# A change to a kernel

A Trainium2 kernel in Tile for eight cores. Each change is traced through the code before it is run; then its result is given, and at the end why.

## The inputs

From the reference program:

~~~python
kernel_name = 'mk_decoder_preln_d1_seqx_r4_79855b'
~~~

The reference program's inputs, by name, type and shape, before any split over the cores:

~~~text
x: bfloat16 [16, 128, 256]
ctx_1024: bfloat16 [16, 128, 256]
L0_attn_Wq: bfloat16 [256, 1024]
L0_attn_Wk: bfloat16 [256, 1024]
L0_attn_Wv: bfloat16 [256, 1024]
L0_attn_Wg: bfloat16 [256, 1024]
L0_attn_Wo: bfloat16 [1024, 256]
L0_xattn_W: bfloat16 [256, 256]
L0_ffn_gate_w: bfloat16 [8, 256]
L0_ffn_down_w: bfloat16 [8, 64, 256]
L0_ffn_down_b: bfloat16 [8, 64]
L0_ffn_up_w: bfloat16 [8, 256, 64]
L0_ffn_up_b: bfloat16 [8, 256]
~~~

## The kernel

This version passes the check below.

~~~python
import numpy as np
from concourse import bass, mybir
from concourse.libnrt import PhysicalAddress, get_dma_mask_from_physical, logical_to_physical_core_id
F32 = mybir.dt.float32
BF16 = mybir.dt.bfloat16
ACT = mybir.ActivationFunctionType
ALU = mybir.AluOpType
AX = mybir.AxisListType
CORES = ("core_a", "core_b", "hbm")
T = 128
D = 256
H = 8
E = 8
NB = 2
WARM = 8
LEVELS = [1, 2, 4, 8, 16, 32, 64]
ORDER = """
G01 G10 SIG01 SIG10 G00 K01 SIG00 K00 KE01 T0_2 G11 KE00 Q01 SIG11 UK01 Q00 KO0 SQk0 QE01 K10 T0_4 QE00 Q11 KE10 T0_8
UQ00 PNk0 SQq0 D0 T0_16 T1_2 S00 T0_32 DE0 T1_4 Q10 QE11 UQ01 PNq0 E00 SQL QE10 T1_8 S01 K11 T1_16 UQ02 PV00 UQ10 NSq0
NSk0 KE11 NRq0 XWt UK02 DQ0 SQk1 KO1 E01 NRk0 S02 UK11 T1_32 D1 VE00 E02 PNk1 UQ03 S10 DE1 PV11 UK03 UQ11 NSk1 XWe E10
S11 NRk1 SQq1 M0 E11 UK12 S03 ME0 UQ12 PNq1 VE11 UK04 S12 E03 M1 UQ04 UQ13 E12 NSq1 S04 UK13 EXL PV10 NRq1 E04 DQ1
UK05 UQ05 S13 PV01 SP03 E13 VE10 UK14 SP01 S05 UQ14 SP02 GWt UK06 UQ06 S14 E501 E500 SP00 UQ15 VE01 S06 E14 UK15 SP13
E600 SP12 S15 SP10 E601 SP11 O00 UK16 E511 UQ16 O01 E510 OE00 ME1 S16 GWe OE01 WO00 E610 E611 O10 WO01 OE10 O11 XB0
ST0 WO10 X10 MV0 OE11 TP0 VX0 WO11 RS0 TE0 PS0 SWAP BI0 XB1 ST1 X11 TP1 KW MV1 NM0 VX1 TE1 NB0 RS1 AL0 PS1 NM1 TA0 KW
RU0 NB1 AE0 AL1 XO0 X20 GEL TA1 KW RU1 AE1 S30 XO1 KW KW KW KW KW KW KW M30 X21 V30 S31 R30 M31 V31 N30 R31 TN0 KW NE0
N31 PG0 PH0 LG0 NH0 MM0 TU0 TN1 KW KW LF0 HG0 DN0 CH0 RD0 NE1 WP0 BI1 ET0 R80 H02 H03 H01 PG1 T10 PH1 WB0 H00 LG1 NH1
MM1 TR0 TU1 PF0 KW KW KW KW LF1 HG1 DN1 CH1 RD1 WP1 MI0 SEND0 H10 R81 H12 H11 ET1 H13 WB1 T11 PF1 TR1 MI1 SEND1
"""
ON_POOL = "T0_2 T0_4 T0_8 T0_16 T0_32 UK03 UQ05 UQ06 T1_4 T1_8 T1_16 UK11 UQ13 H03 SP01 SP02 SP12 SP13".split()
ON_ACT = "KE00 KE01 KE10 KE11 QE11 SQk0 SQq0 E501 SP00 SP03 VE00 VE01 SQk1 SQq1 E510 E610 E511 SP10 SP11 VE10 VE11 XWe ME0 ME1 SQL XB0 X10 TE0 AE0 H00 H02 XB1 X11 TE1 H10 H12".split()
def input_shard_spec():
    return {"x": (CORES, None, None), "ctx_1024": (CORES, None, None)}
def _consts():
    ident = np.eye(128, dtype=np.float32)
    p = np.arange(128)
    diag = (p[:, None] % 32 == np.arange(32)[None, :]).astype(np.float32)
    masks = []
    for h in LEVELS[:5]:
        tcomp = np.array([t for t in range(32) if (t // h) % 2 == 1])
        masks.append(((p[:, None] % 32) // h == tcomp[None, :] // h - 1).astype(np.float32))
    cf = np.zeros((128, 8), np.float32)
    cf[:8, :8] = np.eye(8)
    import ml_dtypes
    cb = np.concatenate([ident, diag] + masks, axis=1).astype(ml_dtypes.bfloat16)
    cm = (np.eye(256) - 1.0 / 256).reshape(2, 128, 256).transpose(1, 0, 2).reshape(128, 512)
    ind = np.repeat(np.eye(4), 128, axis=1)
    return cb, cf, cm.astype(ml_dtypes.bfloat16), ind.astype(ml_dtypes.bfloat16)
def kernel(tc, ins, outs):
    nc = tc.nc
    V, S, P, G, SY = nc.vector, nc.scalar, nc.tensor, nc.gpsimd, nc.sync
    out = outs[0]
    cb_np, cf_np, cm_np, ind_np = _consts()
    cb_d = nc.inline_tensor(cb_np, name="cbconst")
    cf_d = nc.inline_tensor(cf_np, name="cfconst")
    cm_d = nc.inline_tensor(cm_np, name="cmconst")
    ind_d = nc.inline_tensor(ind_np, name="indconst")
    import contextlib
    with contextlib.ExitStack() as ctx:
        sb = ctx.enter_context(tc.sbuf_pool(name="sb", bufs=1))
        wk = ctx.enter_context(tc.sbuf_pool(name="wk", bufs=2))
        pp = ctx.enter_context(tc.psum_pool(name="pp", bufs=2))
        pl = ctx.enter_context(tc.psum_pool(name="pl", bufs=2))
        po_ctx = tc.psum_pool(name="po", bufs=2)
        pools = {"o": po_ctx.__enter__()}
        def ps(pool, shape, dt=F32, name="t"):
            return pool.tile(shape, dt, name=name, tag="x")
        x_sb = sb.tile([128, NB, D], BF16, name="x_sb")
        for b in range(NB):
            SY.dma_start(out=x_sb[:, b], in_=ins["x"][b])
        cb = sb.tile([128, cb_np.shape[1]], BF16, name="cb")
        SY.dma_start(out=cb[:], in_=cb_d[:, :])
        cf = sb.tile([128, cf_np.shape[1]], F32, name="cf")
        W = {}
        for n in ("Wg", "Wk", "Wq", "Wv"):
            W[n] = sb.tile([128, 2, H * 128], BF16, name=n)
            SY.dma_start(out=W[n][:], in_=ins["L0_attn_" + n].rearrange("(c p) n -> p c n", p=128))
        ctxT = sb.tile([128, 2, NB, 128], BF16, name="ctxT")
        SY.dma_start_transpose(out=ctxT[:].rearrange("p a b t -> p a (b t)"), in_=ins["ctx_1024"].rearrange("b t d -> (b t) d"))
        cm = sb.tile([128, 2, D], BF16, name="cm")
        SY.dma_start(out=cm[:], in_=cm_d[:, :].rearrange("p (c s) -> p c s", c=2))
        xw_sb = sb.tile([128, 2, D], BF16, name="xw_sb")
        SY.dma_start(out=xw_sb[:], in_=ins["L0_xattn_W"].rearrange("(c p) d -> p c d", p=128))
        Wo = sb.tile([128, H, D], BF16, name="Wo")
        SY.dma_start(out=Wo[:], in_=ins["L0_attn_Wo"].rearrange("(h p) d -> p h d", p=128))
        uw = sb.tile([128, 2, E, 64], BF16, name="uw")
        for c in range(2):
            SY.dma_start(out=uw[:, c], in_=ins["L0_ffn_up_w"][:, c * 128 : (c + 1) * 128, :].rearrange("e p c -> p e c"))
        dwT = sb.tile([128, 2, 4, 128], BF16, name="dwT")
        SY.dma_start_transpose(out=dwT[:].rearrange("p a i c -> p a (i c)"), in_=ins["L0_ffn_down_w"].rearrange("e c d -> (e c) d"))
        ctx_sb = sb.tile([128, NB, D], BF16, name="ctx_sb")
        SY.dma_start(out=ctx_sb[:], in_=ins["ctx_1024"].rearrange("b t d -> t b d"))
        gw = sb.tile([8, D], BF16, name="gw")
        SY.dma_start(out=gw[:], in_=ins["L0_ffn_gate_w"][:, :])
        SY.dma_start(out=cf[:], in_=cf_d[:, :])
        db = sb.tile([4, 128], BF16, name="db")
        SY.dma_start(out=db[:], in_=ins["L0_ffn_down_b"].rearrange("(i e) c -> i (e c)", e=2))
        ind = sb.tile([4, 512], BF16, name="ind")
        SY.dma_start(out=ind[:], in_=ind_d[:, :])
        ub = sb.tile([128, D], BF16, name="ub")
        G.memset(ub[:], 0.0)
        SY.dma_start(out=ub[0:8, :], in_=ins["L0_ffn_up_b"][:, :])
        uwT = sb.tile([128, 4, D], BF16, name="uwT")
        for c in range(2):
            SY.dma_start_transpose(out=uwT[:, :, c * 128 : c * 128 + 128], in_=uw[:, c].rearrange("p e c -> p (e c)"))
        ident = cb[:, 0:128]
        dmask = cb[:, 128:160]
        mask = lambda i: cb[:, 160 + 16 * i : 176 + 16 * i].bitcast(mybir.dt.uint16)
        eye8 = cf[:, 0:8]
        ones_b = sb.tile([128, 1], BF16, name="ones_b")
        G.memset(ones_b[:], 1.0)
        mean_f = sb.tile([128, 1], F32, name="mean_f")
        G.memset(mean_f[:], 1.0 / 128)
        eps = sb.tile([128, 1], F32, name="eps")
        G.memset(eps[:], 1e-5)
        tiny = sb.tile([128, 8], F32, name="tiny")
        G.memset(tiny[:], 1e-8)
        mhalf = sb.tile([128, 8], F32, name="mhalf")
        G.memset(mhalf[:], -0.5)
        every = sb.tile([128, NB, 8, D], BF16, name="every")
        mine = [sb.tile([128, D], BF16, name=f"mine{b}") for b in range(NB)]
        wz = sb.tile([128, 512], BF16, name="wz")
        xwT = sb.tile([128, 2, 2, 128], BF16, name="xwT")
        gwT = sb.tile([128, 2, 8], BF16, name="gwT")
        M = sb.tile([128, 2, NB * 128], BF16, name="M")
        B = []
        for b in range(NB):
            d = {}
            for n in ("qT", "qP", "kT", "kP", "aB", "sqk", "sqq"):
                d[n] = sb.tile([128, 2, 128, 4], BF16, name=f"{n}{b}")
            d["vS"] = sb.tile([128, H, 128], BF16, name=f"vS{b}")
            d["sml"] = sb.tile([128, H, 32], BF16, name=f"sml{b}")
            d["A"] = sb.tile([128, H, 128], BF16, name=f"A{b}")
            d["oT"] = sb.tile([128, H, 128], BF16, name=f"oT{b}")
            d["xnT"] = sb.tile([128, 2, 128], BF16, name=f"xnT{b}")
            d["rq"] = sb.tile([128, H, 128], BF16, name=f"rq{b}")
            d["rqd"] = nc.dram_tensor(f"rqd{b}", [H, 128], BF16)
            d["x1"] = sb.tile([128, D], F32, name=f"x1_{b}")
            d["x1b"] = sb.tile([128, D], BF16, name=f"x1b_{b}")
            d["x2"] = sb.tile([128, D], F32, name=f"x2_{b}")
            d["lg"] = sb.tile([128, 16], F32, name=f"lg{b}")
            d["mm"] = sb.tile([128, 14], F32, name=f"mm{b}")
            n = 128
            d["Tb"] = {1: d["aB"]}
            for h in (2, 4, 8, 16, 32):
                n //= 2
                d["Tb"][h] = sb.tile([128, 2, n, 4], BF16, name=f"tb{b}_{h}")
            B.append(d)
        def keep_warm(n=1):
            for _ in range(n):
                p = ps(pp, [128, 512], F32, "pwarm")
                P.matmul(p[:], wz[:, 0:128], wz[:], start=True, stop=True)
        def small(shape, dt, name, b=0):
            return sb.tile(shape, dt, name=f"{name}_{b}")
        def stats(src, b, tag):
            st = small([128, 6], F32, "st" + tag, b)
            V.bn_stats(st[:], src)
            mv = small([128, 2], F32, "mv" + tag, b)
            V.bn_aggr(mv[:], st[:])
            return mv
        def rstd_act(mv, b, tag):
            sd = small([128, 1], F32, "sd" + tag, b)
            S.activation(sd[:], mv[:, 1:2], ACT.Sqrt, bias=eps[:])
            rs = small([128, 1], F32, "rs" + tag, b)
            V.reciprocal(rs[:], sd[:])
            return rs
        def tp2(src):
            pt = ps(pp, [128, 2, 128], BF16, "pt")
            for c in range(2):
                P.transpose(pt[:, c, :], src[:, c * 128 : (c + 1) * 128], ident)
            return pt
        def gather(cc, b):
            for arm in tc.SwitchCoreId([mybir.EngineType.Pool], n=512):
                rank = arm.logical % 8
                phys = [logical_to_physical_core_id(arm.logical - rank + r, arm.node_id_4, trn_type="TRN2") for r in range(8)]
                masks = [get_dma_mask_from_physical(p, phys[0]) for p in phys]
                root = PhysicalAddress.from_phys(phys[0])
                cc.remote_dma(every[:, b, rank], mine[b][:], remote_sem=cc.sems[b], pid=root.pnc, routing_id=root.rid, dma_engine_mask=masks[rank])
                if rank == 0:
                    cc.wait_inc(cc.sems[b], sum(m.bit_count() for m in masks), acquire=[every[:, b]])
        STEP = {}
        def on(name):
            return G if name in ON_POOL else S if name in ON_ACT else V
        def copy_on(name, o, i):
            (S.copy if name in ON_ACT else on(name).tensor_copy)(o, i)
        def step(name):
            def deco(f):
                STEP[name] = f
                return f
            return deco
        def make(b):
            d = B[b]
            def proj(hq, wname, tag):
                p = (pp if tag == "x" else pools["o"]).tile([128, 4, 128], F32, name="pj", tag=tag)
                for hi in range(4):
                    h = hq * 4 + hi
                    for c in range(2):
                        P.matmul(p[:, hi, :], W[wname][:, c, h * 128 : (h + 1) * 128], d["xnT"][:, c, :], start=(c == 0), stop=(c == 1))
                return p[:].rearrange("p i t -> p t i")
            for hq in range(2):
                @step(f"G{b}{hq}")
                def _(hq=hq):
                    d[f"G{hq}"] = proj(hq, "Wg", "x")
                @step(f"SIG{b}{hq}")
                def _(hq=hq):
                    S.activation(d["aB"][:, hq], d[f"G{hq}"], ACT.Sigmoid)
                @step(f"K{b}{hq}")
                def _(hq=hq):
                    d[f"K{hq}"] = proj(hq, "Wk", "x0")
                @step(f"KE{b}{hq}")
                def _(hq=hq):
                    copy_on(f"KE{b}{hq}", d["kT"][:, hq], d[f"K{hq}"])
                @step(f"Q{b}{hq}")
                def _(hq=hq):
                    d[f"Q{hq}"] = proj(hq, "Wq", "x1")
                @step(f"QE{b}{hq}")
                def _(hq=hq):
                    copy_on(f"QE{b}{hq}", d["qT"][:, hq], d[f"Q{hq}"])
                @step(f"PV{b}{hq}")
                def _(n=hq):
                    p = d[f"pv{n}"] = pools["o"].tile([128, 4, 128], F32, name="pv", tag=f"x{n}")
                    for c in range(2):
                        P.matmul(p[:].rearrange("p h d -> p (h d)"), d["xnT"][:, c, :], W["Wv"][:, c, n * 512 : (n + 1) * 512], start=(c == 0), stop=(c == 1))
                @step(f"VE{b}{hq}")
                def _(n=hq, name=f"VE{b}{hq}"):
                    if name in ON_ACT:
                        for hi in range(4):
                            hh = n * 4 + hi
                            S.activation(d["vS"][:, hh, :], d[f"pv{n}"][:, hi, :], ACT.Copy, scale=d["rnk"][:, hh : hh + 1])
                    else:
                        hs = slice(4 * n, 4 * n + 4)
                        V.tensor_tensor(d["vS"][:, hs, :], d[f"pv{n}"][:], d["rnk"][:, hs].unsqueeze(2).to_broadcast([128, 4, 128]), ALU.mult)
                @step(f"O{b}{hq}")
                def _(n=hq):
                    o = d[f"po{n}"] = pools["o"].tile([128, 4, 128], F32, name=f"po{b}{n}", tag=f"x{n}")
                    for hi in range(4):
                        P.matmul(o[:, hi, :], d["vS"][:, 4 * n + hi, :], d["A"][:, 4 * n + hi, :], start=True, stop=True)
                @step(f"OE{b}{hq}")
                def _(n=hq):
                    V.tensor_tensor(d["oT"][:, 4 * n : 4 * n + 4, :], d[f"po{n}"][:], d["rq"][:, 4 * n : 4 * n + 4, :], ALU.mult)
            @step(f"KO{b}")
            def _():
                G.tensor_copy(d["kP"][:, :, 1::2, :].rearrange("p g t i -> p (g t) i"), d["kT"][:, :, 1::2, :].rearrange("p g t i -> p (g t) i"))
            for h in (2, 4, 8, 16, 32):
                @step(f"T{b}_{h}")
                def _(h=h):
                    pv = d["Tb"][h // 2][:].rearrange("p g (n two) i -> p (g n) two i", two=2)
                    on(f"T{b}_{h}").tensor_tensor(d["Tb"][h][:].rearrange("p g n i -> p (g n) i"), pv[:, :, 0, :], pv[:, :, 1, :], ALU.mult)
            for key in "kq":
                @step(f"SQ{key}{b}")
                def _(key=key):
                    (S.activation(d["sq" + key][:], d[key + "T"][:], ACT.Square) if f"SQ{key}{b}" in ON_ACT else G.tensor_tensor(d["sq" + key][:], d[key + "T"][:], d[key + "T"][:], ALU.mult))
                @step(f"PN{key}{b}")
                def _(key=key):
                    pn = d["pn" + key] = ps(pp, [128, 8], F32, "pn")
                    for h in range(H):
                        P.matmul(pn[:, h : h + 1], d["sq" + key][:, h // 4, :, h % 4], ones_b[:], start=True, stop=True)
                @step(f"NS{key}{b}")
                def _(key=key):
                    d["ns" + key] = small([128, 8], F32, "ns" + key, b)
                    S.activation(d["ns" + key][:], d["pn" + key][:], ACT.Sqrt)
                @step(f"NR{key}{b}")
                def _(key=key):
                    ns = d["ns" + key]
                    r = d["rnk" if key == "k" else "rqb"] = small([128, 8], F32 if key == "k" else BF16, "rn" + key, b)
                    V.tensor_scalar(ns[:], ns[:], 1e-12, None, ALU.max)
                    with nc.allow_low_precision(reason="1/|q| scales a bf16 product"):
                        V.reciprocal(r[:], ns[:])
            @step(f"DQ{b}")
            def _():
                SY.dma_start(out=d["rqd"].rearrange("h t -> t h"), in_=d["rqb"][:], allow_slow_non_contiguous=True)
                SY.dma_start(out=d["rq"][:].rearrange("p h t -> p (h t)"), in_=d["rqd"].rearrange("h t -> (h t)").unsqueeze(0).to_broadcast([128, H * 128]))
            def upd(li, which):
                X = on(f"U{which.upper()}{b}{li}")
                if li == 0:
                    X.tensor_tensor(d["qP"][:], d["qT"][:], d["aB"][:], ALU.mult)
                    return
                ho = LEVELS[li - 1]
                nb = 64 // ho
                view = lambda a: a[:].rearrange("p g (n two r) i -> p g n two r i", two=2, r=ho)
                Tv = d["Tb"][ho][:].rearrange("p g (n two) i -> p g n two i", two=2)
                if which == "k":
                    dst = view(d["kP"])[:, :, :, 0]
                    src = view(d["kT"])[:, :, :, 0] if ho == 1 else dst
                    tv = Tv[:, :, :, 1]
                    lo, hi = 0, {16: 3, 32: 1}.get(ho, nb)
                else:
                    dst = src = view(d["qP"])[:, :, :, 1]
                    tv = Tv[:, :, :, 0]
                    lo, hi = {16: 1, 32: 1}.get(ho, 0), nb
                if lo == 0 and hi == nb:
                    f = lambda a: a.rearrange("p g n r i -> p (g n) r i")
                    X.tensor_tensor(f(dst), f(src), tv.rearrange("p g n i -> p (g n) i").unsqueeze(2).to_broadcast([128, 2 * nb, ho, 4]), ALU.mult)
                elif hi - lo == 1:
                    X.tensor_tensor(dst[:, :, lo], src[:, :, lo], tv[:, :, lo].unsqueeze(2).to_broadcast([128, 2, ho, 4]), ALU.mult)
                else:
                    for g in range(2):
                        X.tensor_tensor(dst[:, g, lo:hi], src[:, g, lo:hi], tv[:, g, lo:hi].unsqueeze(2).to_broadcast([128, hi - lo, ho, 4]), ALU.mult)
            @step(f"D{b}")
            def _():
                p = d["pd"] = ps(pl, [128, H, 32], F32, "pd")
                for hh in range(H):
                    for j in range(4):
                        r = slice(32 * j, 32 * j + 32)
                        P.matmul(p[r, hh, :], d["kT"][:, hh // 4, r, hh % 4], d["qT"][:, hh // 4, r, hh % 4], start=True, stop=True, skip_group_check=True)
            @step(f"DE{b}")
            def _():
                V.tensor_tensor(d["sml"][:], d["pd"][:], dmask.unsqueeze(1).to_broadcast([128, H, 32]), ALU.mult)
            def scores(li):
                h = LEVELS[li]
                kk = d["kP" if li else "kT"]
                if h <= 16:
                    p = ps(pl, [128, H, 16], F32, "pa")
                    nq = 16 // h
                    for hh in range(H):
                        g, i = hh // 4, hh % 4
                        qv = d["qP"][:, g].rearrange("p (n two r) i -> p n two r i", two=2, r=h)
                        for j in range(4):
                            P.matmul(p[32 * j : 32 * j + 32, hh, :], kk[:, g, 32 * j : 32 * j + 32, i], qv[:, nq * j : nq * j + nq, 1, :, i], start=True, stop=True, skip_group_check=True)
                elif h == 32:
                    p = ps(pl, [128, H, 32], F32, "pb")
                    for hh in range(H):
                        g, i = hh // 4, hh % 4
                        for j in (0, 2):
                            P.matmul(p[32 * j : 32 * j + 32, hh, :], kk[:, g, 32 * j : 32 * j + 32, i], d["qP"][:, g, 32 * j + 32 : 32 * j + 64, i], start=True, stop=True, skip_group_check=True)
                else:
                    p = ps(pl, [64, H, 64], F32, "pc")
                    for hh in range(H):
                        g, i = hh // 4, hh % 4
                        for j in range(2):
                            P.matmul(p[32 * j : 32 * j + 32, hh, :], kk[:, g, 32 * j : 32 * j + 32, i], d["qP"][:, g, 64:128, i], start=True, stop=True, skip_group_check=True)
                d[f"p{li}"] = p
            def masked(li):
                h = LEVELS[li]
                o = d["sml"][:].rearrange("p hh (n two r) -> p hh n two r", two=2, r=h)[:, :, :, 1, :]
                m = mask(li).rearrange("p (n r) -> p n r", r=h).unsqueeze(1).to_broadcast([128, H, 16 // h, h])
                V.copy_predicated(o, m, d[f"p{li}"][:].rearrange("p hh (n r) -> p hh n r", r=h))
            for li in range(7):
                STEP[f"UK{b}{li}"] = lambda li=li: upd(li, "k")
                STEP[f"UQ{b}{li}"] = lambda li=li: upd(li, "q")
                STEP[f"S{b}{li}"] = lambda li=li: scores(li)
                STEP[f"E{b}{li}"] = lambda li=li: masked(li)
            for j in range(2):
                @step(f"E5{b}{j}")
                def _(j=2 * j, n=f"E5{b}{j}"):
                    copy_on(n, d["A"][32 * j : 32 * j + 32, :, 32 * j + 32 : 32 * j + 64], d["p5"][32 * j : 32 * j + 32])
                @step(f"E6{b}{j}")
                def _(hs=slice(4 * j, 4 * j + 4), n=f"E6{b}{j}"):
                    copy_on(n, d["A"][0:64, hs, 64:128], d["p6"][:, hs])
            for j in range(4):
                @step(f"SP{b}{j}")
                def _(r=slice(32 * j, 32 * j + 32), n=f"SP{b}{j}"):
                    copy_on(n, d["A"][r, :, r], d["sml"][r])
            for n in range(2):
                @step(f"WO{b}{n}")
                def _(n=n):
                    if n == 0:
                        d["pw"] = ps(pl, [128, D], F32, "pw")
                        P.matmul(d["pw"][:], ident, x_sb[:, b, :], start=True, stop=False)
                    for h in range(4 * n, 4 * n + 4):
                        P.matmul(d["pw"][:], d["oT"][:, h, :], Wo[:, h, :], start=False, stop=(h == H - 1))
            STEP[f"XB{b}"] = lambda: copy_on(f"XB{b}", d["x1b"][:], d["pw"][:])
            STEP[f"X1{b}"] = lambda: copy_on(f"X1{b}", d["x1"][:], d["pw"][:])
            x1, x2, lg, mm = d["x1"], d["x2"], d["lg"], d["mm"]
            sm = {}
            for nme, shape, dt in (
                ("stx", [128, 6], F32), ("mvx", [128, 2], F32), ("vex", [128, 1], F32), ("rsx", [128, 1], F32),
                ("xcT", [128, 2, 128], BF16), ("nm", [128, 1], F32), ("nb", [128, 1], F32), ("al", [128, 128], BF16), ("ssum", [128, 1], F32),
                ("alT", [128, 128], BF16), ("rsum", [128, 1], F32), ("ste", [128, 6], F32), ("mve", [128, 2], F32), ("vee", [128, 1], F32),
                ("rse", [128, 1], F32), ("xn3", [128, D], BF16), ("pooled", [128, 2], BF16), ("xn3T", [128, 2, 128], BF16),
                ("nh", [128, 1], F32), ("tu", [128, 8], F32), ("left", [128, 16], F32), ("hg", [128, 4, 128], BF16), ("den", [128, 8], F32),
                ("chosen", [128, 8], F32), ("r", [128, 8], F32), ("wp", [128, 4], F32), ("etop", [128, 8], F32), ("tsum", [128, 1], F32),
                ("te8", [128, 8], F32), ("hw", [128, 4, 128], BF16), ("wb8", [128, 8], F32), ("te0", [128, 1], F32),
                ("wpb", [128, 1], BF16), ("te", [128, 1], F32), ("tr", [128, 1], F32),
            ):
                sm[nme] = small(shape, dt, nme, b)
            def tpair(src, key):
                d[key] = ps(pp, [128, 2, 128], BF16, "pt")
                for c in range(2):
                    P.transpose(d[key][:, c, :], src[:, c * 128 : (c + 1) * 128], ident)
            STEP[f"ST{b}"] = lambda: V.bn_stats(sm["stx"][:], d["pw"][:])
            STEP[f"MV{b}"] = lambda: V.bn_aggr(sm["mvx"][:], sm["stx"][:])
            STEP[f"VX{b}"] = lambda: V.tensor_scalar(sm["vex"][:], sm["mvx"][:, 1:2], 1e-5, None, ALU.add)
            STEP[f"RS{b}"] = lambda: G.tensor_tensor(sm["rsx"][:], sm["vex"][:], mhalf[:, 0:1], ALU.pow)
            STEP[f"TP{b}"] = lambda: tpair(d["x1b"], "ptx")
            STEP[f"TE{b}"] = lambda: copy_on(f"TE{b}", sm["xcT"][:], d["ptx"][:])
            @step(f"PS{b}")
            def _():
                p = d["psc"] = ps(pl, [128, 128], F32, "psc")
                for c in range(2):
                    P.matmul(p[:], sm["xcT"][:, c, :], M[:, c, b * 128 : b * 128 + 128], start=(c == 0), stop=(c == 1))
            STEP[f"NM{b}"] = lambda: V.tensor_reduce(sm["nm"][:], d["psc"][:], AX.X, ALU.max, negate=True)
            STEP[f"NB{b}"] = lambda: V.tensor_tensor(sm["nb"][:], sm["nm"][:], sm["rsx"][:], ALU.mult)
            STEP[f"AL{b}"] = lambda: S.activation(sm["al"][:], d["psc"][:], ACT.Exp, bias=sm["nb"][:], scale=sm["rsx"][:], accum_out=sm["ssum"][:])
            @step(f"TA{b}")
            def _():
                d["pta"] = ps(pp, [128, 128], BF16, "pta")
                P.transpose(d["pta"][:], sm["al"][:], ident)
            STEP[f"AE{b}"] = lambda: copy_on(f"AE{b}", sm["alT"][:], d["pta"][:])
            STEP[f"RU{b}"] = lambda: V.reciprocal(sm["rsum"][:], sm["ssum"][:])
            @step(f"XO{b}")
            def _():
                d["pxo"] = pools["f"].tile([128, D], F32, name="pxo", tag="f")
                P.matmul(d["pxo"][:], sm["alT"][:], ctx_sb[:, b, :], start=True, stop=True)
            STEP[f"X2{b}"] = lambda: V.scalar_tensor_tensor(x2[:], d["pxo"][:], sm["rsum"][:], x1[:], ALU.mult, ALU.add)
            STEP[f"S3{b}"] = lambda: V.bn_stats(sm["ste"][:], x2[:])
            STEP[f"M3{b}"] = lambda: V.bn_aggr(sm["mve"][:], sm["ste"][:])
            STEP[f"V3{b}"] = lambda: V.tensor_scalar(sm["vee"][:], sm["mve"][:, 1:2], 1e-5, None, ALU.add)
            STEP[f"R3{b}"] = lambda: G.tensor_tensor(sm["rse"][:], sm["vee"][:], mhalf[:, 0:1], ALU.pow)
            STEP[f"N3{b}"] = lambda: V.tensor_scalar(sm["xn3"][:], x2[:], sm["mve"][:, 0:1], sm["rse"][:], ALU.subtract, ALU.mult)
            STEP[f"TN{b}"] = lambda: tpair(sm["xn3"], "ptn")
            @step(f"NE{b}")
            def _():
                for c in range(2):
                    with nc.allow_low_precision(reason="summed in float32, read by a bf16 matmul"):
                        V.tensor_scalar(sm["xn3T"][:, c, :], d["ptn"][:, c, :], 1.0, None, ALU.mult, ALU.add, accum_out=sm["pooled"][:, c : c + 1])
            @step(f"PG{b}")
            def _():
                d["pg"] = ps(pp, [128, 8], F32, "pgate")
                for dc in range(2):
                    P.matmul(d["pg"][:], sm["pooled"][:, dc : dc + 1].to_broadcast([128, 128]), gwT[:, dc, :], start=(dc == 0), stop=(dc == 1))
            @step(f"BI{b}")
            def _():
                d["ph"] = pools["h"].tile([128, 4, 128], F32, name="ph", tag="h")
                P.matmul(d["ph"][:].rearrange("p i t -> p (i t)"), db[:], ind[:], start=True, stop=False)
            @step(f"PH{b}")
            def _():
                for dc in range(2):
                    for i in range(4):
                        P.matmul(d["ph"][:, i, :], dwT[:, dc, i, :], sm["xn3T"][:, dc, :], start=False, stop=(dc == 1 and i == 3))
            STEP[f"NH{b}"] = lambda: V.tensor_reduce(sm["nh"][:], d["pg"][:], AX.X, ALU.max, negate=True)
            STEP[f"LG{b}"] = lambda: V.tensor_copy(lg[:, 0:8], d["pg"][:])
            STEP[f"TU{b}"] = lambda: S.activation(sm["tu"][:], d["pg"][:], ACT.Tanh, bias=sm["nh"][:])
            STEP[f"MM{b}"] = lambda: V.max(mm[:, 6:14], lg[:, 0:8])
            STEP[f"LF{b}"] = lambda: V.match_replace(sm["left"][:], mm[:, 0:8], lg[:], -3.2e38)
            STEP[f"CH{b}"] = lambda: V.tensor_scalar(sm["chosen"][:], sm["left"][:, 0:8], -3.1e38, None, ALU.is_lt)
            STEP[f"HG{b}"] = lambda: S.activation(sm["hg"][:], d["ph"][:], ACT.Gelu)
            STEP[f"DN{b}"] = lambda: V.tensor_scalar(sm["den"][:], sm["tu"][:], -1.0, 1.0, ALU.mult, ALU.add)
            STEP[f"RD{b}"] = lambda: V.reciprocal(sm["r"][:], sm["den"][:])
            @step(f"WP{b}")
            def _():
                for o in range(2):
                    q = slice(64 * o, 64 * o + 64)
                    V.scalar_tensor_tensor(sm["wp"][q], sm["r"][q, o::2], -0.5, sm["chosen"][q, o::2], ALU.add, ALU.mult)
            STEP[f"ET{b}"] = lambda: V.scalar_tensor_tensor(sm["etop"][:], sm["r"][:], -0.5, sm["chosen"][:], ALU.add, ALU.mult, accum_out=sm["tsum"][:])
            for i in range(4):
                @step(f"H{b}{i}")
                def _(i=i, n=f"H{b}{i}"):
                    if n in ON_ACT:
                        S.activation(sm["hw"][:, i, :], sm["hg"][:, i, :], ACT.Copy, scale=sm["wp"][:, i : i + 1])
                    else:
                        on(n).tensor_scalar(sm["hw"][:, i, :], sm["hg"][:, i, :], sm["wp"][:, i : i + 1], None, ALU.mult)
            @step(f"WB{b}")
            def _():
                with nc.allow_low_precision(reason="one term per row, read by a bf16 matmul"):
                    V.scalar_tensor_tensor(sm["wb8"][:], sm["etop"][:], 1.0, eye8, ALU.mult, ALU.mult, accum_out=sm["wpb"][:])
            STEP[f"R8{b}"] = lambda: V.scalar_tensor_tensor(sm["te8"][:], sm["r"][:], -0.5, tiny[:], ALU.add, ALU.mult, accum_out=sm["te0"][:])
            STEP[f"T1{b}"] = lambda: V.tensor_tensor(sm["te"][:], sm["te0"][:], sm["tsum"][:], ALU.add)
            STEP[f"TR{b}"] = lambda: V.reciprocal(sm["tr"][:], sm["te"][:])
            @step(f"PF{b}")
            def _():
                p = d["pf"] = pools["f"].tile([128, D], F32, name="pf", tag="f")
                P.matmul(p[:], sm["wpb"][:].to_broadcast([128, 128]), ub[:], start=True, stop=False)
                for n in range(4):
                    P.matmul(p[:], sm["hw"][:, n, :], uwT[:, n, :], start=False, stop=(n == 3))
            STEP[f"MI{b}"] = lambda: V.scalar_tensor_tensor(mine[b][:], d["pf"][:], sm["tr"][:], x2[:], ALU.mult, ALU.add)
        for b in range(NB):
            make(b)
        PT = {}
        @step("XWt")
        def _():
            p = PT["xw"] = ps(pp, [128, 2, 256], F32, "ptxw")
            for dc in range(2):
                for c in range(2):
                    P.matmul(p[:, dc, :], xw_sb[:, c, dc * 128 : dc * 128 + 128], cm[:, c, :], start=(c == 0), stop=(c == 1))
        STEP["XWe"] = lambda: copy_on("XWe", xwT[:].rearrange("p a b s -> p a (b s)"), PT["xw"][:])
        for n in range(2):
            @step(f"M{n}")
            def _(n=n):
                p = PT[f"M{n}"] = ps(pp, [128, NB * 128], F32, "pM")
                for dc in range(2):
                    P.matmul(p[:], xwT[:, dc, n, :], ctxT[:, dc].rearrange("p b t -> p (b t)"), start=(dc == 0), stop=(dc == 1))
            STEP[f"ME{n}"] = lambda n=n: copy_on(f"ME{n}", M[:, n, :], PT[f"M{n}"][:])
        @step("GWt")
        def _():
            PT["gw"] = ps(pp, [128, 2, 8], BF16, "ptg")
            for dc in range(2):
                P.transpose(PT["gw"][:, dc, :], gw[:, dc * 128 : dc * 128 + 128], cb[0:8, 0:8])
        STEP["GWe"] = lambda: S.activation(gwT[:], PT["gw"][:], ACT.Copy, scale=1.0 / 256)
        STEP["SQL"] = lambda: S.preload_act_table(ACT.Sqrt)
        STEP["EXL"] = lambda: S.preload_act_table(ACT.Exp)
        STEP["GEL"] = lambda: S.preload_act_table(ACT.Gelu)
        @step("SWAP")
        def _():
            po_ctx.__exit__(None, None, None)
            pools["f"] = ctx.enter_context(tc.psum_pool(name="pf", bufs=2))
            pools["h"] = ctx.enter_context(tc.psum_pool(name="ph", bufs=1))
            pools["w"] = ctx.enter_context(tc.psum_pool(name="pw", bufs=1))
            PT["w"] = pools["w"].tile([128, 512], F32, name="pwarm", tag="w")
        STEP["KW"] = lambda: P.matmul(PT["w"][:], wz[:, 0:128], wz[:], start=True, stop=True)
        ET = mybir.EngineType
        with tc.manual_schedule(engines={ET.PE, ET.Activation, ET.DVE, ET.Pool, ET.SP}):
            V.memset(wz[:], 0.0)
            S.preload_act_table(ACT.Sqrt)
            for b in range(NB):
                V.memset(B[b]["lg"][:, 8:16], -3.0e38)
                V.memset(B[b]["mm"][:, 0:6], -3.0e38)
                G.memset(B[b]["A"][:], 0.0)
            G.memset(every[:], 0.0)
            keep_warm(WARM)
            mvs = [stats(x_sb[:, b, :], b, "a") for b in range(NB)]
            rss = [rstd_act(mvs[b], b, "a") for b in range(1)]
            sd1 = small([128, 1], F32, "sda", 1)
            S.activation(sd1[:], mvs[1][:, 1:2], ACT.Sqrt, bias=eps[:])
            S.preload_act_table(ACT.Sigmoid)
            rs1 = small([128, 1], F32, "rsa", 1)
            rss.append(rs1)
            xns = []
            for b in range(NB):
                if b == 1:
                    V.reciprocal(rs1[:], sd1[:])
                xn = small([128, D], BF16, "xn", b)
                V.tensor_scalar(xn[:], x_sb[:, b, :], mvs[b][:, 0:1], rss[b][:], ALU.subtract, ALU.mult)
                xns.append(xn)
            for b in range(NB):
                pt = tp2(xns[b])
                V.tensor_copy(B[b]["xnT"][:], pt[:])
            with contextlib.ExitStack() as comm:
                for name in ORDER.split():
                    STEP[name]()
                    if name == "SWAP":
                        cc = comm.enter_context(tc.collective(replica_groups=[list(range(8))], shared_outs=[every[:]], sems=NB))
                        STEP["SEND0"] = lambda: gather(cc, 0)
                        STEP["SEND1"] = lambda: gather(cc, 1)
        for b, step in ((0, 2), (1, 8)):
            for r in range(0, 8, step):
                SY.dma_start(out=out.rearrange("(r b) t d -> b t r d", b=NB)[b, :, r : r + step], in_=every[:, b, r : r + step])
~~~

## The check

Each version is built for the chip and then run in the instruction-level simulator with its race detector on. The run must end, and the outputs must be finite and agree with the reference within bounds. A version can fail by a data race, a semaphore race, a deadlock, NaN or inf, wrong values, a read of memory that it has not written, or a refusal by the build. The simulator fills memory that was never written with NaN and refuses most reads of bytes that still belong to an earlier tile. Tile gives a tile its slot at its first write; tiles of one tag take their slots in the order in which the code first writes them, while other ready work may be reordered; a deadlock over slots is found when the kernel is built.

## Change 1, to the kernel above

~~~diff
--- before.py
+++ after.py
@@ -15,19 +15,19 @@
 WARM = 8
 LEVELS = [1, 2, 4, 8, 16, 32, 64]
 ORDER = """
-G01 G10 SIG01 SIG10 G00 K01 SIG00 K00 KE01 T0_2 G11 KE00 Q01 SIG11 UK01 Q00 KO0 SQk0 QE01 K10 T0_4 QE00 Q11 KE10 T0_8
-UQ00 PNk0 SQq0 D0 T0_16 T1_2 S00 T0_32 DE0 T1_4 Q10 QE11 UQ01 PNq0 E00 SQL QE10 T1_8 S01 K11 T1_16 UQ02 PV00 UQ10 NSq0
-NSk0 KE11 NRq0 XWt UK02 DQ0 SQk1 KO1 E01 NRk0 S02 UK11 T1_32 D1 VE00 E02 PNk1 UQ03 S10 DE1 PV11 UK03 UQ11 NSk1 XWe E10
-S11 NRk1 SQq1 M0 E11 UK12 S03 ME0 UQ12 PNq1 VE11 UK04 S12 E03 M1 UQ04 UQ13 E12 NSq1 S04 UK13 EXL PV10 NRq1 E04 DQ1
-UK05 UQ05 S13 PV01 SP03 E13 VE10 UK14 SP01 S05 UQ14 SP02 GWt UK06 UQ06 S14 E501 E500 SP00 UQ15 VE01 S06 E14 UK15 SP13
-E600 SP12 S15 SP10 E601 SP11 O00 UK16 E511 UQ16 O01 E510 OE00 ME1 S16 GWe OE01 WO00 E610 E611 O10 WO01 OE10 O11 XB0
-ST0 WO10 X10 MV0 OE11 TP0 VX0 WO11 RS0 TE0 PS0 SWAP BI0 XB1 ST1 X11 TP1 KW MV1 NM0 VX1 TE1 NB0 RS1 AL0 PS1 NM1 TA0 KW
-RU0 NB1 AE0 AL1 XO0 X20 GEL TA1 KW RU1 AE1 S30 XO1 KW KW KW KW KW KW KW M30 X21 V30 S31 R30 M31 V31 N30 R31 TN0 KW NE0
-N31 PG0 PH0 LG0 NH0 MM0 TU0 TN1 KW KW LF0 HG0 DN0 CH0 RD0 NE1 WP0 BI1 ET0 R80 H02 H03 H01 PG1 T10 PH1 WB0 H00 LG1 NH1
-MM1 TR0 TU1 PF0 KW KW KW KW LF1 HG1 DN1 CH1 RD1 WP1 MI0 SEND0 H10 R81 H12 H11 ET1 H13 WB1 T11 PF1 TR1 MI1 SEND1
+G01 G10 SIG01 SIG10 G00 K00 SIG00 K01 KE00 T0_2 G11 KE01 T0_4 Q01 SQk0 UK01 KO0 Q00 QE01 T0_8 K10 SIG11 QE00 T0_16
+PNk0 KE10 Q11 T0_32 UQ00 SQq0 D0 T1_2 S00 DE0 T1_4 Q10 QE11 UQ01 PNq0 E00 SQL QE10 T1_8 S01 K11 UQ02 UK02 PV00 UQ10
+NSq0 NSk0 KE11 NRq0 XWt T1_16 E01 DQ0 SQk1 NRk0 KO1 S02 UK11 D1 VE00 E02 PNk1 UQ03 S10 DE1 PV01 UK03 UQ11 XWe E10 S11
+NSk1 SQq1 NRk1 M0 E11 T1_32 UK12 S03 UQ12 ME0 PNq1 VE01 UQ04 S12 UK04 PV10 E03 UK13 UQ13 NSq1 EXL S04 NRq1 E12 M1 DQ1
+E04 UQ05 UK05 S13 SP02 PV11 SP01 UQ14 VE10 SP03 E13 S05 UK14 SP00 GWt UK06 E501 S14 E500 UQ06 GWe VE11 E14 UQ15 S06
+UK15 SP10 E600 S15 SP11 O00 E601 UK16 E510 UQ16 O01 E511 OE00 S16 SP12 SP13 OE01 WO00 E610 E611 ME1 O10 WO01 OE10 O11
+XB0 ST0 WO10 X10 MV0 OE11 TP0 VX0 WO11 RS0 TE0 PS0 SWAP BI0 XB1 ST1 X11 NM0 TP1 KW MV1 NB0 TE1 AL0 VX1 PS1 RS1 RU0 TA0
+KW NM1 AE0 NB1 AL1 XO0 KW X20 GEL TA1 KW RU1 AE1 S30 XO1 KW KW KW KW KW KW KW M30 X21 V30 S31 R30 M31 V31 N30 R31 TN0
+KW NE0 N31 PG0 PH0 NH0 LG0 TU0 MM0 TN1 KW KW LF0 HG0 DN0 CH0 RD0 NE1 WP0 ET0 PG1 BI1 H02 H00 H03 R80 NH1 H01 PH1 T10
+WB0 LG1 TU1 TR0 MM1 PF0 KW KW KW DN1 LF1 HG1 RD1 CH1 WP1 ET1 MI0 SEND0 H11 H13 H10 WB1 H12 R81 PF1 T11 TR1 MI1 SEND1
 """
-ON_POOL = "T0_2 T0_4 T0_8 T0_16 T0_32 UK03 UQ05 UQ06 T1_4 T1_8 T1_16 UK11 UQ13 H03 SP01 SP02 SP12 SP13".split()
-ON_ACT = "KE00 KE01 KE10 KE11 QE11 SQk0 SQq0 E501 SP00 SP03 VE00 VE01 SQk1 SQq1 E510 E610 E511 SP10 SP11 VE10 VE11 XWe ME0 ME1 SQL XB0 X10 TE0 AE0 H00 H02 XB1 X11 TE1 H10 H12".split()
+ON_POOL = "T0_4 T0_8 T0_16 T0_32 UQ02 UK03 UQ05 UK06 T1_4 T1_8 T1_16 T1_32 UK11 UK13 H03 SP00 SP03".split()
+ON_ACT = "KE00 KE01 KE10 KE11 QE11 SQk0 SQq0 E500 E601 SP01 VE00 VE01 SQk1 SQq1 E510 E610 E511 E611 SP10 SP11 SP12 SP13 VE10 VE11 XWe ME0 ME1 SQL XB0 X10 AE0 H00 H01 XB1 X11 H11 H13".split()
 def input_shard_spec():
     return {"x": (CORES, None, None), "ctx_1024": (CORES, None, None)}
 def _consts():
~~~

### Trace

1. The diff, hunk by hunk.
- `ORDER`: the same step names in a new sequence. It touches the first-write order of the PSUM tags `po` "x0"/"x1" and many producer/consumer pairs.
- `ON_POOL`: T0_2, UQ06, UQ13, UK11's neighbours and the SP entries change. New on Pool: UQ02, UK06, T1_32, UK13, SP00. Gone from Pool: T0_2, UQ06, UQ13, SP01, SP02, SP12, SP13. UK11 stays.
- `ON_ACT`: new are E500, E601, SP01, E611, SP12, SP13, H01, H11, H13. Gone are E501, SP00, SP03, TE0, TE1, H02, H10, H12.

2. Are all steps still present? Per block, UQ00..06, UK01..06, S00..06, E00..04, E500/501, E600/601, SP00..03 and the block-1 counterparts all appear. T0_2..32, T1_2..32, KO0/1, DQ0/1, both NS/NR pairs, GWt/GWe, XWt/XWe, M0/M1, ME0/ME1, SQL, EXL and GEL appear too. No dropped producer is found.

3. Operands of the moved steps. Does any Pool step touch PSUM, which the Trainium skill's PSUM page forbids? UQ02, UK06, UK13 and T1_32 are `X.tensor_tensor` on `qP`, `kP`, `Tb`, all SBUF. SP00 is `copy_on(n, d["A"][r, :, r], d["sml"][r])`, SBUF to SBUF. UK06 has ho = 32, nb = 2, lo, hi = 0, 1, so it takes the `hi - lo == 1` branch. UK13 has ho = 4, nb = 16 and takes the full branch, the same shape family as UK03. E500, E601 and E611 read PSUM on ScalarE and write SBUF; E501 on VectorE does likewise at partitions 64–95. TE0/TE1 become `V.tensor_copy` from bf16 PSUM to SBUF, a read that page allows. H01, H11, H13 are `ACT.Copy` with a `[128,1]` scale. All legal.

4. Tag "x" of `pp`, two slots. After the warm tiles and two `pt` tiles, whose copies precede ORDER: G01, G10 take both; SIG01, SIG10 free them; G00, then SIG00; G11, then SIG11, which comes before PNk0. PNq0 takes the second slot. XWt would be the third, but `NSq0 NSk0` stand before it. PNk1 takes the other slot. `XWe` and `NSk1` precede M0. PNq1 follows ME0. M1 follows NSq1. GWt takes the slot PNq1 left. GWe and ME1 precede TP0. TP1 takes the other slot; TE0 and TE1 precede TA0. AE0 precedes TA1; AE1 precedes TN0. PG0 takes the second slot after TN0, NE0 has freed TN0's slot and `NH0 LG0 TU0` stand before TN1; NE1 precedes PG1. At most two are live at each first write.

5. Tag "x" of `pl`, two slots. D0, S00, then DE0, E00, then S01. S02 has E01 before it. D1 follows; E02 precedes S10. DE1 and E10 precede S11. E11 precedes S03, then S12. E03 precedes S04. `E12` and `E04` precede S13. E13 precedes S05, then S14. `E501`, `E500` and E14 precede S06. S15 uses the slot of S14. S16 needs a release: E600, E601, E510, E511 all stand before it. WO00 takes the slot of S15; E610/E611 precede WO10. PS0 needs pw0 free: XB0, ST0, X10 all precede it. PS1 needs pw1 free: XB1, ST1, X11 precede it. No slot cycle.

6. `po`. Tag x0: K00, K01, then KE00, KE01, then K10; KE10 precedes K11; PV00 follows; KE11 precedes PV10; VE00 precedes O00; VE10 precedes O10. Tag x1: Q01, Q00, then QE01, QE00, then Q11, Q10, QE11, QE10, PV01, VE01, PV11, VE11, O01, O11. Is PV01's new position, before PV11, a slot problem? QE11 and QE10 are already done, so both slots are free. SWAP closes the pool after OE11, the last reader of its tiles.

7. Gating chain of block 0. Does UK01 read `kT` before it is full? `KE00 T0_2 G11 KE01 T0_4 Q01 SQk0 UK01 KO0`: both halves are written. T0_2 follows SIG01 and SIG00, so `aB` is full. UQ00 follows QE01 and QE00. S00 (kT, qP) precedes UQ01. S01 needs UK01, KO0, UQ01: all earlier. `S01 K11 UQ02 UK02`, then S02, then UQ03 and UK03, then S03, then UQ04 and UK04, then S04, then UQ05 and UK05, then S05, then UK06 and UQ06, then S06. Each in-place update stands after the score reads of the previous level and before its own level.

8. Chain of block 1. SIG11 precedes T1_2. KE11 precedes SQk1, KO1, UK11, D1. UQ10 precedes S10, which precedes UQ11; UK11 and UQ11 precede S11; UK12, UQ12 then S12; UK13, UQ13 then S13; UQ14, UK14 then S14; UQ15, UK15 then S15; UK16, UQ16 then S16. T1_16 moved later, but it stands ahead of UK15/UQ15, its only level users apart from T1_32, and T1_32 stands ahead of UK16.

9. Reads of `A` and `sml`. SP0x copies all of `sml` rows, so E00..E04 must precede: E04 opens its line and SP02 follows. SP10 follows E14. O00 stands before E601; is that a read before the write? O00 uses heads 0–3, `hi in range(4)` with n = 0; E601 writes `hs=slice(4, 8)`. O01, which reads heads 4–7, follows E601. Closed. E510, E511, SP10..13, E610, E611 all precede O10. OE00 needs `rq`: DQ0 is far earlier; DQ1 follows NRq1 and precedes OE10. VE00 follows NRk0, VE10 follows NRk1, so `d["rnk"]` exists.

10. Middle section. VX0, RS0 precede NB0, and NM0 too; AL0 follows NB0; RU0 follows AL0. MV1, VX1, RS1, NM1 precede NB1, then AL1. ME0 and ME1 precede PS0. BI0 holds the one "h" slot until HG0; BI1 stands after HG0. X20 and X21 free the "f" slots before PF0 and PF1. Accumulations of `ph` and `pw` are interleaved with other matmuls, but each live tile has its own bank, so their `start=True` clears do not meet.

11. Tail. LG0, MM0, LF0, CH0; NH0, TU0, DN0, RD0; then WP0, ET0. R80 and ET0 precede T10, then TR0. H00..H03 and WB0 precede PF0, then MI0, SEND0. Block 1: `LG1 TU1 TR0 MM1`, `DN1 LF1 HG1 RD1 CH1 WP1 ET1`, H11, H13, H10, WB1, H12, R81, PF1, T11, TR1, MI1, SEND1. Does rank 0's Pool wait in SEND0 block work that feeds SEND1? No `G` step follows SEND0 except SEND1: the H1 steps are on ScalarE and VectorE. The semaphores `cc.sems[b]` and their counts are untouched.

12. ScalarE tables. SIG11 precedes SQL; NSq0, NSk0, NSk1, NSq1 all precede EXL; AL0 and AL1 precede GEL. Function and preload stay paired.

13. Forecast: every moved read has its writer earlier, and every third tile of a tag has its releases earlier. The riskiest spot is O00 ahead of E601, closed by the head slices; next is S16's slot, closed by E600/E601 and E511 ahead of it. A pass is expected.

Verdict before the run: it passes the check (chance of passing: 94 in 100).

### Result

The version passed the check.

## Why change 1 passed

A near version deadlocked:

~~~text
concourse.bass_interp.DeadlockException: Deadlock detected!
Tile pwarm_1029 (needed by I-1030, InstMatmult from kernel.py::151) is waiting for a slot of tag 'x' of pool 'pp' (bufs=2); all of that tag's slots are held by pM_872, ptg_991.
If the tiles on a line above must be live at the same time, raise bufs= for their tag or give some of them another tag.
Core 0, ins I-1041, InstMatmult from kernel.py::330 deadlocked waiting for instruction I-1030, InstMatmult from kernel.py::151 to start in instruction I-1041
Core 0, ins I-1042, InstMatmult from kernel.py::330 deadlocked waiting for instruction I-1041, InstMatmult from kernel.py::330 to start in instruction I-1042
[cut]
~~~

From that version to this one:

~~~diff
--- before.py
+++ after.py
@@ -16,17 +16,17 @@
 LEVELS = [1, 2, 4, 8, 16, 32, 64]
 ORDER = """
-G01 G10 SIG01 SIG10 G00 K01 SIG00 K00 KE01 T0_2 G11 KE00 Q01 SIG11 UK01 Q00 KO0 SQk0 QE01 K10 T0_4 QE00 Q11 KE10 T0_8
-UQ00 PNk0 SQq0 D0 T0_16 T1_2 S00 T0_32 DE0 T1_4 Q10 QE11 UQ01 PNq0 E00 SQL QE10 T1_8 S01 K11 T1_16 UQ02 PV00 UQ10 NSq0
-NSk0 KE11 NRq0 XWt UK02 DQ0 SQk1 KO1 E01 NRk0 S02 UK11 T1_32 D1 VE00 E02 PNk1 UQ03 S10 DE1 PV11 UK03 UQ11 NSk1 XWe E10
-S11 NRk1 SQq1 M0 E11 UK12 S03 ME0 UQ12 PNq1 VE11 UK04 S12 E03 M1 UQ04 UQ13 E12 NSq1 S04 UK13 EXL PV10 NRq1 E04 DQ1
-UK05 UQ05 S13 PV01 SP03 E13 VE10 UK14 SP01 S05 UQ14 SP02 GWt UK06 UQ06 S14 KP E501 E500 SP00 UQ15 VE01 S06 E14 UK15
-SP13 E600 SP12 S15 SP10 E601 SP11 O00 UK16 E511 UQ16 O01 E510 OE00 ME1 S16 GWe OE01 WO00 E610 E611 O10 WO01 OE10 O11
-XB0 ST0 WO10 X10 MV0 OE11 TP0 VX0 WO11 RS0 TE0 PS0 SWAP BI0 XB1 ST1 X11 TP1 KW MV1 NM0 VX1 TE1 NB0 RS1 AL0 PS1 NM1 TA0
-KW RU0 NB1 AE0 AL1 XO0 X20 GEL TA1 KW RU1 AE1 S30 XO1 KW KW KW KW KW KW KW M30 X21 V30 S31 R30 M31 V31 N30 R31 TN0 KW
-NE0 N31 PG0 PH0 LG0 NH0 MM0 TU0 TN1 KW KW LF0 HG0 DN0 CH0 RD0 NE1 WP0 BI1 ET0 R80 H02 H03 H01 PG1 T10 PH1 WB0 H00 LG1
-NH1 MM1 TR0 TU1 PF0 KW KW KW KW LF1 HG1 DN1 CH1 RD1 WP1 MI0 SEND0 H10 R81 H12 H11 ET1 H13 WB1 T11 PF1 TR1 MI1 SEND1
+G01 G10 SIG01 SIG10 G00 K00 SIG00 K01 KE00 T0_2 G11 KE01 T0_4 Q01 SQk0 UK01 KO0 Q00 QE01 T0_8 K10 SIG11 QE00 T0_16
+PNk0 KE10 Q11 T0_32 UQ00 SQq0 D0 T1_2 S00 DE0 T1_4 Q10 QE11 UQ01 PNq0 E00 SQL QE10 T1_8 S01 K11 UQ02 UK02 PV00 UQ10
+NSq0 NSk0 KE11 NRq0 XWt T1_16 E01 DQ0 SQk1 NRk0 KO1 S02 UK11 D1 VE00 E02 PNk1 UQ03 S10 DE1 PV01 UK03 UQ11 XWe E10 S11
+NSk1 SQq1 NRk1 M0 E11 T1_32 UK12 S03 UQ12 ME0 PNq1 VE01 UQ04 S12 UK04 PV10 E03 UK13 UQ13 NSq1 EXL S04 NRq1 E12 M1 DQ1
+E04 UQ05 UK05 S13 SP02 PV11 SP01 UQ14 VE10 SP03 E13 S05 UK14 SP00 GWt UK06 E501 S14 E500 UQ06 GWe VE11 E14 UQ15 S06
+UK15 SP10 E600 S15 SP11 O00 E601 UK16 E510 UQ16 O01 E511 OE00 S16 SP12 SP13 OE01 WO00 E610 E611 ME1 O10 WO01 OE10 O11
+XB0 ST0 WO10 X10 MV0 OE11 TP0 VX0 WO11 RS0 TE0 PS0 SWAP BI0 XB1 ST1 X11 NM0 TP1 KW MV1 NB0 TE1 AL0 VX1 PS1 RS1 RU0 TA0
+KW NM1 AE0 NB1 AL1 XO0 KW X20 GEL TA1 KW RU1 AE1 S30 XO1 KW KW KW KW KW KW KW M30 X21 V30 S31 R30 M31 V31 N30 R31 TN0
+KW NE0 N31 PG0 PH0 NH0 LG0 TU0 MM0 TN1 KW KW LF0 HG0 DN0 CH0 RD0 NE1 WP0 ET0 PG1 BI1 H02 H00 H03 R80 NH1 H01 PH1 T10
+WB0 LG1 TU1 TR0 MM1 PF0 KW KW KW DN1 LF1 HG1 RD1 CH1 WP1 ET1 MI0 SEND0 H11 H13 H10 WB1 H12 R81 PF1 T11 TR1 MI1 SEND1
 """
-ON_POOL = "T0_2 T0_4 T0_8 T0_16 T0_32 UK03 UQ05 UQ06 T1_4 T1_8 T1_16 UK11 UQ13 H03 SP01 SP02 SP12 SP13".split()
-ON_ACT = "KE00 KE01 KE10 KE11 QE11 SQk0 SQq0 E501 SP00 SP03 VE00 VE01 SQk1 SQq1 E510 E610 E511 SP10 SP11 VE10 VE11 XWe ME0 ME1 SQL XB0 X10 TE0 AE0 H00 H02 XB1 X11 TE1 H10 H12".split()
+ON_POOL = "T0_4 T0_8 T0_16 T0_32 UQ02 UK03 UQ05 UK06 T1_4 T1_8 T1_16 T1_32 UK11 UK13 H03 SP00 SP03".split()
+ON_ACT = "KE00 KE01 KE10 KE11 QE11 SQk0 SQq0 E500 E601 SP01 VE00 VE01 SQk1 SQq1 E510 E610 E511 E611 SP10 SP11 SP12 SP13 VE10 VE11 XWe ME0 ME1 SQL XB0 X10 AE0 H00 H01 XB1 X11 H11 H13".split()
 def input_shard_spec():
     return {"x": (CORES, None, None), "ctx_1024": (CORES, None, None)}
@@ -488,5 +488,4 @@
         STEP["GWe"] = lambda: S.activation(gwT[:], PT["gw"][:], ACT.Copy, scale=1.0 / 256)
         STEP["SQL"] = lambda: S.preload_act_table(ACT.Sqrt)
-        STEP["KP"] = lambda: keep_warm()
         STEP["EXL"] = lambda: S.preload_act_table(ACT.Exp)
         STEP["GEL"] = lambda: S.preload_act_table(ACT.Gelu)
~~~

The place where this could most easily have broken is tag "x" of `pp`, two slots, after `GWt`. From there `pM` of M1 and `ptg` are both live until `ME1` and `GWe` read them. The next first write of that tag needs one of those reads done, and that read must not be queued behind work that waits for this write. Here it is `TP0`, and `GWe` (after `UQ06`) and `ME1` (after `E611`) both precede it. The `KW` steps do not count here: they stand after `SWAP` and write `PT["w"]` from pool "pw".

The near version shows the slot rule. Its `KP` was `keep_warm()`, whose `pwarm` comes from `ps(pp, ...)`, tag "x", and stood after `S14`, ahead of `ME1` and `GWe`. The message says so: `pwarm_1029` waits while the slots are held by `pM_872, ptg_991`. The engines are scheduled by hand, so the cycle likely closes this way: on ScalarE `E511` stands ahead of `ME1` and `GWe`. `E511` needs `S15`, and `S15` is behind `KP` on TensorE. The message shows later matmuls (I-1041, I-1042) blocked behind I-1030.

The rule comes from the code (`bufs=2`) and the message. This version removes `KP` from `ORDER` and from `STEP`. `KP` in the new order is not run. The pass settles nothing about the chip.

The trace in hindsight. The forecast was right. Step 4 decided it: "GWe and ME1 precede TP0" is the condition that the near version's `KP`, a first write of that tag ahead of both reads, did not meet. Step 13 ranks O00 ahead of E601 and S16's slot as the riskiest spots, not this one, though both are correctly closed by the head slices and by E600/E601.

Step 1 is false in "New on Pool: UQ02, UK06, T1_32, UK13, SP00": SP03 is new on Pool too, six entries. It is harmless, since SP03 copies `sml` to `A`, both SBUF.

Step 11's question about a Pool wait needs no answer: `cc.wait_inc` executes nothing by default.

The pass settles, for the simulator, the slot and ordering doubts of steps 4 to 9. No step rested on left-out lines.

To carry over. When `ORDER` is rearranged or a step is inserted in a hand-scheduled kernel, walk each PSUM tag's first writes and check that, with two slots, the release of one of the two live at a third tile's first write (with one slot, of the one live at the second tile's) is not queued behind work waiting on the new tile.
